# A change to a kernel

A Trainium2 kernel in raw Bass. Each change is traced through the code before it is run; then its result is given, and at the end why.

## The inputs

From the reference program:

~~~python
kernel_name = 'mk_gnn_preln_d2_gnn_r8_7c408c'
~~~

The reference program's inputs, by name, type and shape:

~~~text
x: float32 [6250, 256]
src: int32 [200000]
dst: int32 [200000]
edge_attr_64: float32 [200000, 64]
edge_type_16: int32 [200000]
edge_weight1: float32 [200000, 1]
L0_gnn_Wq: float32 [256, 256]
L0_gnn_Wk: float32 [256, 256]
L0_gnn_Wv: float32 [256, 256]
L0_gnn_W1: float32 [64, 256]
L0_gnn_b1: float32 [256]
L0_gnn_W2: float32 [256, 8]
L0_gnn_b2: float32 [8]
L0_gnn_Wo: float32 [256, 256]
L0_gnn_bo: float32 [256]
L1_gnn_weight: float32 [16, 256, 256]
L1_gnn_gate_weight: float32 [16, 256, 1]
~~~

## The kernel

This version passes the check below. Parts that the changes do not touch are left out, as marked.

~~~python
from contextlib import ExitStack
import concourse.bass as bass
from concourse import mybir
F32 = mybir.dt.float32
BF16 = mybir.dt.bfloat16
I32 = mybir.dt.int32
ALU = mybir.AluOpType
ACT = mybir.ActivationFunctionType
AX = mybir.AxisListType
P = 128
N, E, D, H, FE, RELS = 6250, 200000, 256, 8, 64, 16
HD = D // H
HD1 = HD + 1
BLOCKS = -(-N // P)
NPAD = BLOCKS * P
LAST_ROWS = N - (BLOCKS - 1) * P
GE = 2 * P
GROUPS = 16 * BLOCKS
FULL_GROUPS = E // GE
TAIL = E - FULL_GROUPS * GE
EPAD = GROUPS * GE
U = 4
STEPS = GROUPS + BLOCKS - 1
ITERS = STEPS // U
CHUNKS = GROUPS // U
TSTEPS = STEPS + U
TCOLS = 2 * TSTEPS
GCOLS = 2 * GROUPS
PADNODE = NPAD - 1
BIG = 1.0e30
EPS = 1.0e-5
Q32 = P // U
R = 8
CH = STEPS // R
KV = D + H * HD1
PENS = 770
LINE = 44
LINES = 160
WIN = 16 * (2 + 1 + 2 + U)
assert STEPS % (2 * R) == 0 and GROUPS % U == 0 and GROUPS * GE >= E and PADNODE >= N
def wait(eng, sem, value):
    if isinstance(value, int) and value <= 0:
        return
    eng.wait_ge(sem, value)
def hold(eng, sem, value, passed):
    eng.wait_ge(sem, value)
    eng.sem_inc(passed, 1)
def build(nc, x, src, dst, edge_attr, edge_type, edge_weight, wq, wk, wv, w1, b1, w2, b2, wo, bo,
          rel_w, gate_w, out):
    kv_d = nc.dram_tensor("kv_d", [NPAD, KV], F32, kind="Internal").ap()
    dstrow_d = nc.dram_tensor("dstrow_d", [TSTEPS, 2 * P], BF16, kind="Internal").ap()
    pens_d = nc.dram_tensor("pens_d", [TSTEPS, PENS], BF16, kind="Internal").ap()
    line_d = nc.dram_tensor("line_d", [1, CH, LINES], F32, kind="Internal").ap()
    src_d = nc.dram_tensor("src_d", [P, TCOLS], I32, kind="Internal").ap()
# ... lines 55 to 61 stand in the diff
            return ctx.enter_context(nc.sbuf_tensor(name, shape, dt))
        t = {}
        t["dst"] = sb("t_dst", [P, TCOLS])
        t["steps"] = sb("t_steps", [P, TSTEPS], I32)
        t["block"] = t["steps"][0:1, :]
        t["groups"] = t["steps"][32:33, :]
        t["gbase"] = t["steps"][64:65, 0:CH]
        t["iota"] = sb("t_iota", [P, P])
        t["node"] = sb("t_node", [P, 1])
        t["ident"] = sb("t_ident", [P, P])
        t["eps"] = sb("t_eps", [P, 1])
        t["one"] = sb("t_one", [P, 1])
        edge_tables(nc, t, src, dst, edge_type, edge_weight, dstrow_d, pens_d, line_d, src_d, rel_d, norm_d, past_d)
        with ExitStack() as att_ctx:
            att = att_ctx.enter_context(nc.sbuf_tensor("att", [P, BLOCKS, H, HD1], F32, side="right"))
            with nc.sbuf_tensor("q", [P, BLOCKS, D], F32) as q:
                node_projections(nc, t, q, att, x, wq, wk, wv, kv_d)
                attend(nc, t, q, att, edge_attr, w1, b1, w2, b2, kv_d, mlp_d, dstrow_d, pens_d, line_d, src_d)
            with nc.sbuf_tensor("x1", [P, BLOCKS, D], F32) as x1:
                messages(nc, t, att, x1, x, wo, bo, rel_w, gate_w, msg_d)
                att_ctx.close()
                message_sums(nc, t, x1, msg_d, rel_d, norm_d, past_d, out)
def phase(nc):
    ctx = ExitStack()
    sems = []
    def clear():
        nc.clear_and_free_semaphores(sems)
        nc.all_engine_barrier()
    ctx.callback(clear)
    def sb(name, shape, dt=F32):
        return ctx.enter_context(nc.sbuf_tensor(name, shape, dt))
    def ps(name, shape, dt=F32):
        return ctx.enter_context(nc.psum_tensor(name, shape, dt))
    def sem(name, n=None):
        if n is None:
            sems.append(nc.alloc_semaphore(name))
            return sems[-1]
        return [sem(f"{name}{i}") for i in range(n)]
    return ctx, sb, ps, sem
def edge_tables(nc, t, src, dst, edge_type, edge_weight, dstrow_d, pens_d, line_d, src_d, rel_d, norm_d, past_d):
    ctx, sb, ps, sem = phase(nc)
    J = -(-GROUPS // P)
    FULL_J = FULL_GROUPS // P
    REST = FULL_GROUPS - FULL_J * P
    PADROWS = GROUPS - FULL_J * P
    with ctx:
# ... lines 108 to 146 left out
        turned = [ps(f"turned{i}", [P, 512]) for i in range(4)]
        count = [ps(f"count{i}", [P, 512]) for i in range(2)]
        joint = [ps(f"joint{i}", [P, 512]) for i in range(2)]
# ... lines 150 to 185 left out
        def _(sp):
# ... lines 187 to 203 left out
            with nc.allow_non_contiguous_dma(reason="784 numbers"):
                sp.dma_start(past_d[:, 0:FULL_J * P].rearrange("a (j p) -> (a p) j", p=P), past[:, 0:FULL_J]).then_inc(stored, 16)
                sp.dma_start(past_d[:, FULL_J * P:GROUPS].rearrange("a p -> p a"), past[0:PADROWS, FULL_J:FULL_J + 1]).then_inc(stored, 16)
# ... lines 207 to 234 left out
        def _(pe):
# ... lines 236 to 246 left out
            for n, (f, to, half, k) in enumerate(jobs):
                if n >= 4:
                    pe.wait_ge(turned_taken if n >= 8 else dst_taken, n - 7 if n >= 8 else n - 3)
                if n < STEP_JOBS:
                    for i, (j, a, b) in enumerate(spans(half, BLOCKS - 1)):
                        rows = P if j < FULL_J else PADROWS
                        last = nc.tensor.matmul(turned[n % 4][:, a - half * HS:b - half * HS], f[0:rows, j, k::2], pick[0:rows, j, a:b],
                                                start=(i == 0), stop=(b == half * HS + HS), skip_group_check=True)
# ... lines 255 to 262 left out
            def on_line(to, half, column, shift, first, last):
                parts = [(j, max(a, j * P + shift), b) for j, a, b in spans(half, BLOCKS - 1 + shift) if max(a, j * P + shift) < b]
                for i, (j, a, b) in enumerate(parts):
                    rows = P if j < FULL_J else PADROWS
                    done = nc.tensor.matmul(to[0:1, a - half * HS:b - half * HS], column[0:rows, j:j + 1], pick[0:rows, j, a - shift:b - shift],
                                            start=(first and i == 0), stop=(last and i == len(parts) - 1), skip_group_check=True)
# ... lines 269 to 284 left out
        def _(act):
            for n, (f, to, half, k) in enumerate(jobs):
# ... lines 287 to 289 left out
                a, b = (half * HS, half * HS + HS) if n < STEP_JOBS else (half * HG, min(half * HG + HG, GROUPS))
# ... lines 291 to 300 left out
        def _(dve):
# ... lines 302 to 333 left out
            for half in range(2):
# ... lines 335 to 339 left out
                nc.vector.tensor_scalar(t["gbase"][:, c0:c1], count[half][64:65, R * c0 - a:HS:R][:, 0:c1 - c0], float(GROUPS - R), None, ALU.min)
# ... lines 341 to 370 left out
            nc.vector.tensor_scalar(base[:, :, :], step_of(grpf, 0)[:, :, 0:1], float(GROUPS - R), None, ALU.min)
# ... lines 372 to 384 left out
def blocks_loop(eng, body, last=BLOCKS):
# ... lines 386 to 392 left out
def node_projections(nc, t, q, att, x, wq, wk, wv, kv_d):
    ctx, sb, ps, sem = phase(nc)
# ... lines 395 to 401 left out
    with ctx:
# ... lines 403 to 411 left out
        turned = [ps(f"xT{i}", [P, 512]) for i in range(2)]
        qq = [ps(f"qq{i}", [P, 512]) for i in range(3)]
        kv = [ps(f"kv{i}", [P, 512]) for i in range(3)]
# ... lines 415 to 436 left out
        def _(sp):
            def load(i):
# ... lines 439 to 441 left out
                rows = x[bass.ds(i * (B * P), full * P), :].rearrange("(j p) d -> p j d", p=P)
# ... lines 443 to 450 left out
            def stores(i):
                for j in range(B):
                    n = B * i + j
                    sp.wait_ge(kv_ready, n + 1)
                    sp.dma_start(kv_d[bass.ds(n * P, P), :], kvo[:, j, :]).then_inc(kv_stored[j], 16)
# ... lines 456 to 471 left out
        def _(dve):
# ... lines 473 to 490 left out
            def iteration(i, more):
                for j in range(B):
                    if more:
# ... lines 494 to 497 left out
                        elif j == 2:
# ... lines 499 to 501 left out
                        elif j == 3:
                            aggregate(i + 1, (3, 4, 5, 6))
                        elif j == 5:
# ... lines 505 to 507 left out
                        elif j == 6:
# ... lines 509 to 522 left out
        def _(act):
            def root(i):
                act.wait_ge(mv_ready, B * (i + 1))
                nc.scalar.activation(std[:, :, :], mv[:, :, 1:2], ACT.Sqrt, bias=t["eps"][:, 0:1]).then_inc(std_ready, 1)
            def take_turned(n, j):
                act.wait_ge(turned_ready, n + 1)
                wait(act, proj_ready, n + 1 - BACK[j])
                nc.scalar.activation(hT[:, SLOT[j], :, :], turned[TURN[j]][:, 0:2 * P].rearrange("p (c n) -> p c n", c=2),
                                     ACT.Relu).then_inc(hT_ready, 1)
            def iteration(i, more):
                for j in range(B):
# ... lines 534 to 540 left out
                    nc.scalar.activation(q[:, bass.ds(n, 1), :].rearrange("p a d -> p (a d)"), qq[s][:, 0:D], ACT.Copy,
# ... lines 542 to 549 left out
            take_turned(0, 0)
            batches(act, iteration)
        @block.tensor
        def _(pe):
            def turn(n, j):
                pe.wait_ge(xn_ready, n + 1)
                wait(pe, hT_ready, n + 1 - TURN_BACK[j])
                for c in range(2):
                    last = nc.tensor.transpose(turned[TURN[j]][:, c * P:(c + 1) * P], xn[:, j, c * P:(c + 1) * P], t["ident"][:, :])
                last.then_inc(turned_ready, 1)
            def iteration(i, more):
                for j in range(B):
                    n = B * i + j
                    s = SLOT[j]
                    if j < B - 1 or more:
                        turn(n + 1, (j + 1) % B)
                    pe.wait_ge(hT_ready, n + 1)
                    wait(pe, kv_ready, n + 1 - BACK[j])
                    for c in range(2):
                        nc.tensor.matmul(qq[s][:, 0:D], hT[:, s, c, :], w[:, c, 0:D], start=(c == 0), stop=(c == 1))
                    for c in range(2):
                        last = nc.tensor.matmul(kv[s][:, :], hT[:, s, c, :], w[:, c, D:3 * D], start=(c == 0), stop=(c == 1))
                    last.then_inc(proj_ready, 1)
            pe.wait_ge(w_in, 48)
            turn(0, 0)
            batches(pe, iteration)
IN_RANGE = "counted on the chip: s - BLOCKS < group(s) <= s and below GROUPS, block(s) = s - group(s)"
def block_of(nc, eng, t, s):
    return nc.values_load(t["block"][0:1, bass.ds(s, 1)], engines=(eng.engine,), min_val=0, max_val=BLOCKS - 1,
                          skip_runtime_bounds_check_because=IN_RANGE)
IN_RANGE = "counted on the chip: s - BLOCKS < group(s) <= s and below GROUPS, block(s) = s - group(s)"
def block_of(nc, eng, t, s):
    return nc.values_load(t["block"][:, bass.ds(s, 1)], engines=(eng.engine,), min_val=0, max_val=BLOCKS - 1,
                          skip_runtime_bounds_check_because=IN_RANGE)
SLOTS = 2 * R
LATE = R + 3
PICKS = 4
HOTS2 = 2
PASSES = STEPS // SLOTS
def attend(nc, t, q, att, edge_attr, w1, b1, w2, b2, kv_d, mlp_d, dstrow_d, pens_d, line_d, src_d):
    ctx, sb, ps, sem = phase(nc)
    RH = R * H
    with ctx:
        w1s = sb("w1s", [P, D])
        w2s = sb("w2s", [P, 2, Q32])
        b1s = sb("b1s", [P, 2])
# ... lines 596 to 603 stand in the diff
        far_dst = sb("far_dst", [P, 2, P])
        onehot = sb("onehot", [P, HOTS2, 2, P])
        idx = sb("idx", [P, 2, 2 * R], I32)
# ... lines 607 to 613 stand in the diff
        less_head = sb("less_head", [RH, R, H])
        place = sb("place", [RH, R, H])
        firstmax = sb("firstmax", [1, H, R])
        fwd = sb("fwd", [RH, GE])
        top = sb("top", [RH, GE])
        lastmax = sb("lastmax", [1, H, R + 1])
        carried = sb("carried", [1, H, R + 1])
        onward = sb("onward", [1, H, R])
        before = sb("before", [1, RH])
        after = sb("after", [1, RH])
        newmax = sb("newmax", [1, H])
        fall = sb("fall", [1, H])
        first_node = sb("first_node", [1, P])
# ... lines 627 to 633 stand in the diff
        p_soft = ps("p_soft", [P, 512])
        p_score = p_soft[0:RH, 0:GE]
        p_back = p_soft[:, GE:GE + 2 * RH]
        p_line = p_soft[0:1, GE + 2 * RH:GE + 4 * RH]
        p_ends = p_soft[0:RH, GE + 2 * RH:GE + 2 * RH + 2]
        p_scale = p_soft[:, GE + 2 * RH + H:GE + 2 * RH + 2 * H]
        w_in = sem("w1_in")
        w2_cleared = sem("w2_cleared")
        cleared = sem("at_cleared")
# ... lines 643 to 650 stand in the diff
        dsts_in = sem("dsts_in", 2)
        idx_in = sem("kv_idx_in", 2)
        emlp_in = sem("emlp_in")
        pens_in = sem("pens_in")
        line_in = sem("line_in")
        shift_in = sem("shift_in")
        place_ready = sem("place_ready")
        gathered = sem("kv_in", SLOTS)
        far_ready = sem("far_ready")
        pick_ready = sem("pickT_ready")
        fard_ready = sem("fard_ready")
        hot_ready = sem("hot_ready")
        q_done = sem("q_done")
        prod_done = sem("prod_done")
        dots_done = sem("dots_done")
        score_done = sem("score_done")
        fwd_done = sem("fwd_done")
        top_done = sem("top_done")
        line_up = sem("line_up")
        link = sem("line_link")
        line_done = sem("line_done")
        line_down = sem("line_down")
        ends_link = sem("ends_link")
        drop_done = sem("drop_done")
        drop_turned = sem("drop_turned")
        scale_ready = sem("scale_ready")
        wgt_ready = sem("wgt_ready")
        weighed = sem("weighed")
        summed = sem("summed")
        added = sem("added")
        scaled = sem("scaled")
        pool_go = sem("at_pool_go")
        dve_go = sem("at_dve_go")
        pe_go = sem("at_pe_go")
        block = ctx.enter_context(nc.Block())
        acc = att[:, :, :, :].rearrange("p b h c -> p b (h c)")
        chunks = edge_attr[0:FULL_GROUPS * GE, :].rearrange("(g p k) f -> p g (k f)", p=P, k=2)
        def first(i):
            return isinstance(i, int) and i == 0
        def passes(eng, body):
            body(0)
            with eng.Fori(1, CHUNKS // 4 - 2) as i:
                body(i)
            for i in range(CHUNKS // 4 - 2, PASSES + 1):
                body(i)
        def is_step(s):
            return not isinstance(s, int) or 0 <= s < STEPS
        def is_chunk(c):
            return not isinstance(c, int) or 0 <= c < CH
        def is_quad(m):
            return not isinstance(m, int) or 0 <= m < CHUNKS
        @block.sync
        def _(sp):
            def load_dsts(i, pair):
                if not first(i):
                    sp.wait_ge(pick_ready, U * i + 2 * pair + 2 - U)
                two = dstrow_d[bass.ds(U * i + 2 * pair, 2), :].rearrange("(a s) e -> a (s e)", a=1)
                sp.dma_start(dsts[:, 2 * pair:2 * pair + 2, :].rearrange("p s e -> p (s e)"),
                             two.to_broadcast([P, 4 * P])).then_inc(dsts_in[pair], 16)
            def load_idx(c, half):
                if not (isinstance(c, int) and c < 2):
                    sp.wait_ge(prod_done, R * (c - 1))
                sp.dma_start(idx[:, half, :], src_d[:, bass.ds(2 * R * c, 2 * R)]).then_inc(idx_in[half], 16)
            def load_ef(m):
                if not first(m):
                    sp.wait_ge(ef_turned, m)
                if isinstance(m, int) and m == CHUNKS - 1:
                    g = U * m
                    sp.dma_start(raw[:, 0:FULL_GROUPS - g, :], chunks[:, g:FULL_GROUPS, :]).then_inc(ef_in, 16)
                    sp.dma_start(raw[0:TAIL // 2, FULL_GROUPS - g, :],
                                 edge_attr[FULL_GROUPS * GE:E, :].rearrange("(p k) f -> p (k f)", k=2)).then_inc(ef_in, 16)
                else:
# ... lines 723 to 729 stand in the diff
                    sp.wait_ge(score_done, c)
# ... lines 731 to 737 stand in the diff
                    sp.wait_ge(drop_done, c)
                sp.dma_start(pens[:, :], pens_d[bass.ds(R * c, R), :].unsqueeze(1).to_broadcast([R, H, PENS])).then_inc(pens_in, 16)
                sp.dma_start(line[:, :], line_d[:, bass.ds(c, 1), 0:LINES - R].rearrange("a c e -> a (c e)")).then_inc(line_in, 16)
            def body(i):
                for v in range(U):
                    m = U * i + v
                    if is_step(U * m + U):
                        load_dsts(m + 1, 0)
# ... lines 746 to 758 stand in the diff
            for k in range(2):
                sp.dma_start(w1s[k * FE:(k + 1) * FE, :], w1[:, :]).then_inc(w_in, 16)
            with nc.allow_non_contiguous_dma(reason="256 numbers"):
                sp.dma_start(b1s[:, :], b1.rearrange("(c p) -> p c", p=P)).then_inc(w_in, 16)
                sp.wait_ge(w2_cleared, 2)
                for half in range(2):
                    sp.dma_start(w2s[:, half, 0:Q32:Q32 // H], w2[half * P:(half + 1) * P, :]).then_inc(w_in, 16)
                for g in range(U):
# ... lines 767 to 774 stand in the diff
        def _(pool):
            def body(i):
                for u in range(SLOTS):
                    if not is_step(SLOTS * i + u):
                        return
                    half = u // R
                    if u % R == 0:
                        hold(pool, idx_in[half], 16 * (i + 1), pool_go)
                    if not first(i):
                        hold(pool, summed, SLOTS * i + u + 1 - SLOTS, pool_go)
                    for k in range(2):
                        c = 2 * (u % R) + k
                        pool.indirect_dma_start(rows[:, u, k, :], None, kv_d[:, :],
                                                bass.IndirectOffsetOnAxis(idx[:, half, c:c + 1], 0)).then_inc(gathered[u], 16)
            pool.memset(w2s[:, :, :], 0.0).then_inc(w2_cleared, 1)
            pool.memset(b2s[:, :], 0.0).then_inc(w2_cleared, 1)
            pool.memset(lastmax[:, :, 0:1], -BIG).then_inc(cleared, 1)
            pool.memset(after[:, :], -BIG).then_inc(cleared, 1)
            for h in range(H):
                pool.memset(less_head[:, :, h:h + 1], -float(h)).then_inc(cleared, 1)
            passes(pool, body)
        @block.scalar
        def _(act):
# ... lines 798 to 814 stand in the diff
                    act.wait_ge(dsts_in[u // 2], 16 * (n + 1))
                if not first(s):
                    act.wait_ge(pick_ready, s)
                nc.scalar.activation(far_node[:, :], dsts[:, u, :], ACT.Abs, scale=-1.0, bias=t["node"][:, 0:1]).then_inc(far_ready, 1)
            def pick(s, u):
                act.wait_ge(far_ready, s + 1)
                if not (isinstance(s, int) and s < PICKS):
                    act.wait_ge(q_done, s + 1 - PICKS)
                nc.scalar.activation(pickT[:, u, :], far_node[:, :], ACT.Relu, scale=-1.0,
                                     bias=t["one"][:, 0:1]).then_inc(pick_ready, 1)
            def measure_dst(s):
                if not first(s):
                    act.wait_ge(hot_ready, s)
                for k in range(2):
                    nc.scalar.activation(far_dst[:, k, :], t["iota"][:, :], ACT.Abs, scale=-1.0,
                                         bias=t["dst"][:, bass.ds(2 * s + k, 1)]).then_inc(fard_ready, 1)
            def hot(s, x):
                act.wait_ge(fard_ready, 2 * s + 2)
                if not (isinstance(s, int) and s < HOTS2):
                    act.wait_ge(summed, s + 1 - HOTS2)
                nc.scalar.activation(onehot[:, x, :, :], far_dst[:, :, :], ACT.Relu, scale=-1.0,
                                     bias=t["one"][:, 0:1]).then_inc(hot_ready, 1)
            def weights(c, x):
                act.wait_ge(drop_turned, c + 1)
                if not first(c):
                    act.wait_ge(scaled, c)
                nc.scalar.activation(scale[:, :], p_scale, ACT.Exp).then_inc(scale_ready, 1)
                if not (isinstance(c, int) and c < 2):
                    act.wait_ge(weighed, R * (c - 1))
                nc.scalar.activation(wgt[:, x, :, :, :].rearrange("p k r h -> p k (r h)"),
                                     p_back.rearrange("p (k e) -> p k e", k=2), ACT.Exp).then_inc(wgt_ready, 1)
            def body(i):
                for u in range(SLOTS):
                    s = SLOTS * i + u
                    m = U * i + u // U
                    c = 2 * i + u // R - 1
                    if is_step(s + 3):
# ... lines 852 to 864 stand in the diff
                        hot(s - LATE, (u - LATE) % HOTS2)
                    if u % R == 3 and is_chunk(c):
                        weights(c, (u // R - 1) % 2)
            for s in range(3):
                measure(s, s, 0)
# ... lines 870 to 904 stand in the diff
                pe.wait_ge(pick_ready, s + 1)
                if not (isinstance(s, int) and s < 2):
                    pe.wait_ge(prod_done, s - 1)
                for k in range(2):
                    last = nc.tensor.matmul(p_q[u % 2][:, k * D:(k + 1) * D], pickT[:, u % PICKS, k * P:(k + 1) * P],
# ... lines 910 to 916 stand in the diff
                    hold(pe, wgt_ready, c, pe_go)
# ... lines 918 to 925 stand in the diff
                nc.tensor.transpose(p_line[:, RH:2 * RH], top[:, GE - 1:GE], t["ident"][0:RH, 0:RH]).then_inc(line_up, 1)
            def down(c):
                hold(pe, line_done, c + 1, pe_go)
                nc.tensor.transpose(p_ends[:, 0:1], before[:, :], t["ident"][0:1, 0:1])
                nc.tensor.transpose(p_ends[:, 1:2], after[:, :], t["ident"][0:1, 0:1])
                nc.tensor.matmul(p_scale, first_node[:, :], fall[:, :], start=True, stop=True).then_inc(line_down, 1)
            def turn_drop(c):
                hold(pe, drop_done, c + 1, pe_go)
                for k in range(2):
                    last = nc.tensor.transpose(p_back[:, k * RH:(k + 1) * RH], fwd[:, k::2], t["ident"][0:RH, 0:RH])
                last.then_inc(drop_turned, 1)
            def add_up(s, u):
                pe.wait_ge(hot_ready, s + 1)
                pe.wait_ge(weighed, s + 1)
                if not (isinstance(s, int) and s < 2):
                    pe.wait_ge(added, s - 1)
                for k in range(2):
                    last = nc.tensor.matmul(sums[u % 2][:, 0:KV - D], onehot[:, u % HOTS2, k, :], rows[:, u % SLOTS, k, D:KV],
                                            start=(k == 0), stop=(k == 1))
                last.then_inc(summed, 1)
            def body(i):
                for u in range(SLOTS):
                    s = SLOTS * i + u
                    m = U * i + u // U
                    c = 2 * i + u // R - 1
                    if is_step(s + 1):
                        select(s + 1, u + 1)
                    if is_chunk(c) and u % R < 4:
                        if u % R == 0:
                            score(c, (u // R - 1) % 2)
                        elif u % R == 1:
                            up(c)
                        elif u % R == 2:
# ... lines 959 to 974 stand in the diff
            pe.wait_ge(w_in, WIN)
            turn_ef(0)
# ... lines 977 to 984 stand in the diff
            def dot(s, u, n, x):
                dve.wait_ge(q_done, s + 1)
                dve.wait_ge(gathered[u], 32 * (n + 1))
                if not first(s):
                    dve.wait_ge(dots_done, s)
                nc.vector.tensor_tensor(prod[:, :, :], p_q[u % 2][:, :].rearrange("p (k d) -> p k d", k=2), rows[:, u, :, 0:D],
                                        ALU.mult).then_inc(prod_done, 1)
                dve.wait_ge(prod_done, s + 1)
                if u % R == 0 and not (isinstance(s, int) and s < 2 * R):
                    dve.wait_ge(score_done, n * 2 + u // R - 1)
                nc.vector.tensor_reduce(dots[:, x, :, u % R, :], prod[:, :, :].rearrange("p k (h c) -> p k h c", h=H),
                                        AX.X, ALU.add).then_inc(dots_done, 1)
            def scans(c):
                hold(dve, score_done, c + 1, dve_go)
                hold(dve, pens_in, 16 * (c + 1), dve_go)
                if not first(c):
                    hold(dve, drop_turned, c, dve_go)
                nc.vector.tensor_tensor_scan(fwd[:, :], pens[:, 0:GE], p_score, -BIG, ALU.add, ALU.max).then_inc(fwd_done, 1)
                hold(dve, fwd_done, c + 1, dve_go)
                nc.vector.tensor_tensor_scan(top[:, ::-1], pens[:, 1:GE + 1][:, ::-1], fwd[:, ::-1], -BIG, ALU.add, ALU.max).then_inc(top_done, 1)
            LINKS = 9
            def chain(c, s0):
                def linked(n, scan=False):
                    if scan:
                        hold(dve, link, LINKS * c + n, dve_go)
                    else:
                        dve.wait_ge(link, LINKS * c + n)
                flat = lambda x: x[:, :, :].rearrange("a h r -> a (h r)")
                by_head = lambda x: x.rearrange("a (r h) -> a h r", h=H)
                pen = lambda x, w: line[:, x:x + w].unsqueeze(1).to_broadcast([1, H, w])
                hold(dve, line_in, 16 * (c + 1), dve_go)
                dve.wait_ge(line_up, c + 1)
                nc.vector.tensor_copy(lastmax[:, :, 1:R + 1], by_head(p_line[:, RH:2 * RH])).then_inc(link, 1)
                nc.vector.tensor_copy(firstmax[:, :, :], by_head(p_line[:, 0:RH])[:, :, ::-1]).then_inc(link, 1)
                nc.vector.tensor_scalar(first_node[:, :], t["iota"][0:1, :], t["dst"][0:1, bass.ds(2 * s0, 1)], None,
                                        ALU.is_equal).then_inc(link, 1)
                linked(1, True)
                nc.vector.tensor_tensor_scan(flat(carried), line[:, 0:H * (R + 1)], flat(lastmax), -BIG, ALU.add, ALU.max).then_inc(link, 1)
                linked(2, True)
                nc.vector.tensor_tensor_scan(flat(onward), line[:, H * (R + 1):H * (2 * R + 1)], flat(firstmax), -BIG, ALU.add, ALU.max).then_inc(link, 1)
                linked(4)
                nc.vector.tensor_tensor(by_head(before[:, :]), carried[:, :, 0:R], pen(136, R), ALU.add).then_inc(link, 1)
                nc.vector.tensor_copy(lastmax[:, :, 0:1], carried[:, :, R:R + 1]).then_inc(link, 1)
                linked(5)
                nc.vector.tensor_tensor(by_head(after[:, :])[:, :, 0:R - 1], onward[:, :, R - 2::-1], pen(144, R - 1),
                                        ALU.add).then_inc(link, 1)
# ... lines 1031 to 1034 left out
            def put(c):
                dve.wait_ge(shift_in, 16 * (c + 1))
                if not first(c):
                    dve.wait_ge(score_done, c)
                nc.vector.scalar_tensor_tensor(out=place[:, :, :], in0=shift[:, :].unsqueeze(2).to_broadcast([RH, R, H]),
                                               scalar=t["node"][0:RH, 0:1], in1=less_head[:, :, :], op0=ALU.subtract,
                                               op1=ALU.is_equal).then_inc(place_ready, 1)
            def drop(c):
# ... lines 1043 to 1051 left out
                nc.vector.tensor_tensor(fwd[:, :], p_score, top[:, :], ALU.subtract).then_inc(drop_done, 1)
# ... lines 1053 to 1057 left out
            def rescale(s, c):
                b = block_of(nc, dve, t, s)
                dve.wait_ge(scale_ready, c + 1)
                if not first(s):
                    dve.wait_ge(added, s)
                to = att[:, bass.ds(b, 1), :, :].rearrange("p b h c -> p (b h) c")
                nc.vector.tensor_tensor(to, to, scale[:, :].unsqueeze(2).to_broadcast([P, H, HD1]), ALU.mult).then_inc(scaled, 1)
            def add(s, u, c):
# ... lines 1066 to 1069 left out
                if not first(s):
                    dve.wait_ge(added, s)
                to = acc[:, bass.ds(b, 1), :]
                nc.vector.tensor_tensor(to, to, sums[u % 2][:, 0:KV - D].unsqueeze(1), ALU.add).then_inc(added, 1)
            def body(i):
                for u in range(SLOTS):
# ... lines 1076 to 1081 left out
                    if is_chunk(c) and u % R < 3:
                        if u % R == 0:
                            scans(c)
                        elif u % R == 1:
# ... lines 1086 to 1101 left out
GTURNS = GROUPS // RING
# ... lines 1103 to 1106 left out
assert STEPS % RING == 0 and GROUPS % RING == 0 and TSTEPS >= STEPS
def messages(nc, t, att, x1, x, wo, bo, rel_w, gate_w, msg_d):
    ctx, sb, ps, sem = phase(nc)
    QUARTERS = 4
    with ctx:
# ... lines 1112 to 1129 left out
        p_oT = ps("p_oT", [P, 512])
        p_o = ps("p_o", [P, 512])
        p_xT = ps("p_xT", [P, 512])
        p_g = ps("p_g", [P, 512])
        p_m = [ps(f"p_m{i}", [P, 512]) for i in range(4)]
# ... lines 1135 to 1170 left out
        def _(sp):
            def load(b, s, n, rows=P):
                wait(sp, x1_ready, b - 1)
                sp.dma_start(xin[0:rows, s, :], x[bass.ds(b * P, rows), :]).then_inc(x_in[s], 16)
            def store(b):
                for q in range(QUARTERS):
# ... lines 1177 to 1179 left out
                    sp.dma_start(table[bass.ds(b * P, P), 4 * q:4 * q + 4, :], msg[:, 4 * q:4 * q + 4, :]).then_inc(msg_stored[q], 16)
# ... lines 1181 to 1215 left out
        def _(dve):
            def normalise(b, s, n):
                a = att[:, bass.ds(b, 1), :, :].rearrange("p b h c -> p (b h) c")
# ... lines 1219 to 1223 left out
            def residual(b, s, n):
                to = x1[:, bass.ds(b, 1), :].rearrange("p b d -> p (b d)")
# ... lines 1226 to 1232 left out
            def layer_norm(b, s, n):
                to = x1[:, bass.ds(b, 1), :].rearrange("p b d -> p (b d)")
# ... lines 1235 to 1260 left out
        def _(act):
# ... lines 1262 to 1264 left out
            def root(b, s, n):
                act.wait_ge(ln_link, 3 * b + 2)
                nc.scalar.activation(std[:, :], mv[:, 1:2], ACT.Sqrt, bias=t["eps"][:, 0:1]).then_inc(std_ready, 1)
            def take_hT(b, s, n):
                act.wait_ge(xT_done, b + 1)
                nc.scalar.activation(hT[:, s, :, :], p_xT[:, 0:2 * P].rearrange("p (c n) -> p c n", c=2), ACT.Relu).then_inc(hT_ready, 1)
# ... lines 1271 to 1358 left out
def group_sums(nc, t, x1, msg_d, rel_d, norm_d, past_d, agg, out):
    ctx, sb, ps, sem = phase(nc)
    with ctx:
# ... lines 1362 to 1365 left out
        past = sb("m_past", [1, GROUPS], I32)
        sums = [ps(f"m_sums{i}", [P, 512]) for i in range(BANKS)]
# ... lines 1368 to 1387 left out
        def _(pool):
            def body(i):
                for u in range(RING):
# ... lines 1391 to 1394 left out
                    for k in range(2):
                        c = 2 * (u % 2) + k
                        pool.indirect_dma_start(rows[:, u, k, :], None, msg_d[:, :],
                                                bass.IndirectOffsetOnAxis(idx[:, u // 2, c:c + 1], 0)).then_inc(gathered[u], 16)
            turns(pool, body, GTURNS)
        @block.sync
        def _(sp):
            def free(g):
                done = nc.values_load(past[:, bass.ds(g, 1)], engines=(sp.engine,), min_val=1, max_val=STEPS,
                                      skip_runtime_bounds_check_because=IN_RANGE)
                hold(sp, summed, done & 1023, freed)
            def body(i):
                for v in range(PAIRS_IN_RING):
# ... lines 1408 to 1411 left out
                    sp.dma_start(idx[:, v, :], rel_d[:, bass.ds(2 * g, 4)]).then_inc(idx_in[v], 16)
# ... lines 1413 to 1415 left out
                    elif v == 0:
# ... lines 1417 to 1428 left out
        def _(act):
            def body(i):
                for u in range(RING):
                    g = RING * i + u
                    act.wait_ge(gathered[u], 32 * (i + 1))
                    for k in range(2):
                        last = nc.scalar.activation(rows[:, u, k, :], rows[:, u, k, :], ACT.Copy, scale=norm[:, bass.ds(2 * g + k, 1)])
# ... lines 1436 to 1439 left out
        def _(pe):
            def body(i):
                for u in range(RING):
                    s = RING * i + u
                    groups = nc.values_load(t["groups"][:, bass.ds(s, 1)], engines=(pe.engine,), min_val=1, max_val=GROUPS,
# ... lines 1445 to 1449 left out
                    for k in range(2):
                        last = nc.tensor.matmul(sums[u % BANKS][:, 0:D], onehot[:, u % HOTS, k, :],
                                                rows[:, bass.ds((groups + RING - 1) & (RING - 1), 1), k, :].rearrange("p a d -> p (a d)"),
# ... lines 1453 to 1456 left out
        def _(dve):
            def prepare(i, u):
# ... lines 1459 to 1461 left out
                nc.vector.tensor_tensor(onehot[:, u % HOTS, :, :], t["iota"][:, :].unsqueeze(1).to_broadcast([P, 2, P]),
                                        t["dst"][:, bass.ds(2 * s, 2)].unsqueeze(2).to_broadcast([P, 2, P]),
                                        ALU.is_equal).then_inc(onehot_ready, 1)
            def add(s, u):
# ... lines 1466 to 1469 left out
                to = agg[:, bass.ds(b, 1), :]
                nc.vector.tensor_tensor(to, to, sums[u % BANKS][:, 0:D].unsqueeze(1), ALU.add).then_inc(added, 1)
                if isinstance(s, int) and s >= GROUPS - 1:
                    leave(s - GROUPS + 1, s)
# ... lines 1474 to 1497 left out
def kernel(**inputs):
# ... lines 1499 to 1504 left out
    for name in _INS:
        a = _np.ascontiguousarray(inputs[name])
        arrays[f"in_{name}_dram"] = a
        args.append(nc.dram_tensor(f"in_{name}_dram", a.shape, _mybir.dt.from_np(a.dtype), kind="ExternalInput").ap())
    args.append(nc.dram_tensor("out_0_dram", (N, D), F32, kind="ExternalOutput").ap())
# ... lines 1510 to 1512 left out
~~~

## The check

Each version is built for the chip and then run in the instruction-level simulator with its race detector on. The run must end, and the outputs must be finite and agree with the reference within bounds. A version can fail by a data race, a semaphore race, a deadlock, NaN or inf, wrong values, a read of memory that it has not written, or a refusal by the build. The simulator fills memory that was never written with NaN and refuses most reads of bytes that still belong to an earlier tile.

## Change 1, to the kernel above

~~~diff
--- before.py
+++ after.py
@@ -55,7 +55,7 @@
     rel_d = nc.dram_tensor("rel_d", [P, GCOLS], I32, kind="Internal").ap()
     norm_d = nc.dram_tensor("norm_d", [P, GCOLS], F32, kind="Internal").ap()
     past_d = nc.dram_tensor("past_d", [1, GROUPS], I32, kind="Internal").ap()
-    mlp_d = nc.dram_tensor("mlp_d", [GROUPS * H, GE], F32, kind="Internal").ap()
+    mlp_d = nc.dram_tensor("mlp_d", [GROUPS * 2 * H, P], F32, kind="Internal").ap()
     msg_d = nc.dram_tensor("msg_d", [RELS * NPAD, D], F32, kind="Internal").ap()
     with ExitStack() as ctx:
         def sb(name, shape, dt=F32):
@@ -596,8 +596,8 @@
         b2s = sb("b2s", [P, 1])
         raw = sb("ef_raw", [P, U, P])
         efT = sb("efT", [P, U, P])
-        hid = sb("hid", [P, 2, U, P])
-        mlp = sb("mlp", [P, P, 2])
+        hid = sb("hid", [P, 2, 2, 2, P])
+        mlp = sb("mlp", [P, 2, P])
         dsts = sb("dsts", [P, U, 2 * P], BF16)
         far_node = sb("far_node", [P, 2 * P])
         pickT = sb("pickT", [P, PICKS, 2 * P])
@@ -607,7 +607,7 @@
         rows = sb("kv_rows", [P, SLOTS, 2, KV])
         prod = sb("prod", [P, 2, D])
         dots = sb("dots", [P, 2, 2, R, H])
-        emlp = sb("emlp", [RH, GE])
+        emlp = sb("emlp", [RH, 2, P])
         pens = sb("pens", [RH, PENS], BF16)
         line = sb("line", [1, LINES - R])
         shift = sb("shift", [RH, R])
@@ -627,7 +627,9 @@
         ends = sb("ends", [RH, 2])
         wgt = sb("wgt", [P, 2, 2, R, H])
         scale = sb("scale", [P, H])
-        p_hid = [ps(f"p_hid{i}", [P, 512]) for i in range(2)]
+        hid_banks = ps("p_hid", [P, 1024])
+        p_hid = [hid_banks[:, 0:512], hid_banks[:, 512:1024]]
+        both = hid_banks[:, :].rearrange("p (k e) -> p k e", k=2)
         p_mlp = ps("p_mlp", [P, 512])
         p_q = [ps(f"p_q{i}", [P, 512]) for i in range(2)]
         sums = [ps(f"sums{i}", [P, 512]) for i in range(2)]
@@ -643,8 +645,8 @@
         ef_in = sem("ef_in")
         ef_turned = sem("ef_turned")
         efT_ready = sem("efT_ready")
-        hid_done = sem("hid_done", 2)
-        hid_ready = sem("hid_ready", 2)
+        hid_done = sem("hid_done")
+        hid_ready = sem("hid_ready")
         mlp_done = sem("mlp_done")
         mlp_taken = sem("mlp_taken")
         mlp_stored = sem("mlp_stored")
@@ -723,7 +725,8 @@
                     sp.dma_start(raw[:, :, :], chunks[:, bass.ds(U * m, U), :]).then_inc(ef_in, 16)
             def store_mlp(m):
                 sp.wait_ge(mlp_taken, m + 1)
-                sp.dma_start(mlp_d[bass.ds(U * H * m, U * H), :], mlp[0:P:Q32 // H, :, :].rearrange("r p k -> r (p k)")).then_inc(mlp_stored, 16)
+                sp.dma_start(mlp_d[bass.ds(2 * U * H * m, 2 * U * H), :].rearrange("(j r) e -> r j e", j=2),
+                             mlp[0:P:Q32 // H, :, :]).then_inc(mlp_stored, 16)
             def load_chunk(c, quads):
                 sp.wait_ge(mlp_stored, 16 * quads)
                 if not first(c):
@@ -731,7 +734,9 @@
                     sp.wait_ge(place_ready, c)
                 g = nc.values_load(t["gbase"][:, bass.ds(c, 1)], engines=(sp.engine,), min_val=0, max_val=GROUPS - R,
                                    skip_runtime_bounds_check_because=IN_RANGE)
-                sp.dma_start(emlp[:, :], mlp_d[bass.ds(H * g, RH), :]).then_inc(emlp_in, 16)
+                rows_of = mlp_d[bass.ds(2 * H * g, 2 * RH), :].rearrange("(r k h) e -> k r h e", k=2, h=H)
+                for k in range(2):
+                    sp.dma_start(emlp[:, k, :], rows_of[k]).then_inc(emlp_in, 16)
                 sp.dma_start(shift[:, :], line_d[:, bass.ds(c, 1), LINES - R:LINES].rearrange("a c e -> (a c) e")
                              .to_broadcast([RH, R])).then_inc(shift_in, 16)
                 if not first(c):
@@ -746,13 +751,13 @@
                         load_dsts(m + 1, 1)
                     if v % 2 == 0 and is_chunk(2 * i + v // 2 + 1):
                         load_idx(2 * i + v // 2 + 1, (v // 2 + 1) % 2)
+                    if is_quad(m + 2):
+                        load_ef(m + 2)
+                    if is_quad(m):
+                        store_mlp(m)
                     if v % 2 == 1 and is_chunk(2 * i + v // 2):
                         quads = m + 1 if not isinstance(m, int) else min(m + 1, CHUNKS)
                         load_chunk(2 * i + v // 2, quads)
-                    if is_quad(m + 3):
-                        load_ef(m + 3)
-                    if is_quad(m + 1):
-                        store_mlp(m + 1)
             load_idx(0, 0)
             for pair in range(2):
                 load_dsts(0, pair)
@@ -767,8 +772,6 @@
                     sp.dma_start(b2s[g * Q32:(g + 1) * Q32:Q32 // H, :], b2.rearrange("(h a) -> h a", a=1)).then_inc(w_in, 16)
             load_ef(0)
             load_ef(1)
-            store_mlp(0)
-            load_ef(2)
             passes(sp, body)
             sp.wait_ge(mlp_stored, 16 * CHUNKS)
         @block.gpsimd
@@ -798,17 +801,16 @@
             def take_ef(m):
                 act.wait_ge(ef_turned, m + 1)
                 nc.scalar.activation(efT[:, :, :], p_hid[0][:, :].rearrange("p (g e) -> p g e", g=U), ACT.Copy).then_inc(efT_ready, 1)
-            def take_hidden(m, half):
-                act.wait_ge(hid_done[half], m + 1)
-                for k in range(2):
-                    nc.scalar.activation(hid[:, k, :, :], p_hid[k][:, :].rearrange("p (g e) -> p g e", g=U), ACT.Relu,
-                                         bias=b1s[:, half:half + 1]).then_inc(hid_ready[half], 1)
+            def take_hidden(pair):
+                act.wait_ge(hid_done, pair + 1)
+                for half in range(2):
+                    nc.scalar.activation(hid[:, half, :, :, :].rearrange("p k g e -> p k (g e)"), both[:, :, half * GE:(half + 1) * GE], ACT.Relu,
+                                         bias=b1s[:, half:half + 1]).then_inc(hid_ready, 1)
             def take_mlp(m):
                 act.wait_ge(mlp_done, m + 1)
                 if not first(m):
                     act.wait_ge(mlp_stored, 16 * m)
-                nc.scalar.activation(mlp[:, :, :].rearrange("r p k -> r k p"),
-                                     p_mlp[:, 0:2 * P].rearrange("r (k p) -> r k p", k=2),
+                nc.scalar.activation(mlp[:, :, :], p_mlp[:, 0:2 * P].rearrange("r (j p) -> r j p", j=2),
                                      ACT.Identity, bias=b2s[:, :]).then_inc(mlp_taken, 1)
             def measure(s, u, n):
                 if u % 2 == 0:
@@ -852,13 +854,12 @@
                         measure(s + 3, (u + 3) % U, m + (u % U + 3) // U)
                     if is_step(s - LATE):
                         measure_dst(s - LATE)
-                    if is_quad(m + 1):
-                        if u % U < 2:
-                            take_hidden(m + 1, u % U)
-                        elif u % U == 2:
-                            take_mlp(m + 1)
-                    if u % U == 3 and is_quad(m + 2):
-                        take_ef(m + 2)
+                    if u % U == 0 and is_quad(m + 1):
+                        take_ef(m + 1)
+                    if u % U == 1 and is_quad(m):
+                        take_mlp(m)
+                    if u % 2 == 1 and is_quad(m + 1):
+                        take_hidden(2 * (m + 1) + u % U // 2)
                     if is_step(s + 3):
                         pick(s + 3, (u + 3) % PICKS)
                     if is_step(s - LATE):
@@ -870,35 +871,40 @@
                 pick(s, s)
             act.wait_ge(w_in, WIN)
             take_ef(0)
-            take_hidden(0, 0)
-            take_hidden(0, 1)
-            take_mlp(0)
-            take_ef(1)
+            take_hidden(0)
+            take_hidden(1)
             passes(act, body)
         @block.tensor
         def _(pe):
             def turn_ef(m):
                 pe.wait_ge(ef_in, 16 * (m + 1) if not (isinstance(m, int) and m == CHUNKS - 1) else 16 * (CHUNKS + 1))
+                if not first(m):
+                    pe.wait_ge(hid_ready, 4 * m)
                 for g in range(U):
                     last = nc.tensor.transpose(p_hid[0][:, g * P:(g + 1) * P], raw[:, g, :], t["ident"][:, :])
                 last.then_inc(ef_turned, 1)
-            def hidden(m, half):
-                if half == 0:
+            def hidden(m, j):
+                if j == 0:
                     pe.wait_ge(efT_ready, m + 1)
-                for k in range(2):
-                    last = nc.tensor.matmul(p_hid[k][:, :], w1s[k * FE:(k + 1) * FE, half * P:(half + 1) * P],
-                                            efT[k * FE:(k + 1) * FE, :, :], start=True, stop=True)
-                last.then_inc(hid_done[half], 1)
-            def mlp_out(m, half):
-                if half == 0 and not first(m):
+                if not (first(m) and j == 0):
+                    pe.wait_ge(hid_ready, 4 * m + 2 * j)
+                for half in range(2):
+                    for k in range(2):
+                        last = nc.tensor.matmul(p_hid[k][:, half * GE:(half + 1) * GE], w1s[k * FE:(k + 1) * FE, half * P:(half + 1) * P],
+                                                efT[k * FE:(k + 1) * FE, 2 * j:2 * j + 2, :], start=True, stop=True)
+                last.then_inc(hid_done, 1)
+            def mlp_out(m, j):
+                if j == 0 and not first(m):
                     pe.wait_ge(mlp_taken, m)
-                pe.wait_ge(hid_ready[half], 2 * m + 2)
-                for k in range(2):
-                    for g in range(U):
-                        last = nc.tensor.matmul(p_mlp[g * Q32:(g + 1) * Q32, k * P:(k + 1) * P], w2s[:, half, :],
-                                                hid[:, k, g, :], start=(half == 0 and k == 0), stop=(half == 1),
-                                                skip_group_check=True)
-                if half == 1:
+                pe.wait_ge(hid_ready, 4 * m + 2 * j + 2)
+                for half in range(2):
+                    for g in range(2):
+                        for k in range(2):
+                            c = 2 * g + k
+                            last = nc.tensor.matmul(p_mlp[c * Q32:(c + 1) * Q32, j * P:(j + 1) * P], w2s[:, half, :],
+                                                    hid[:, half, k, g, :], start=(half == 0), stop=(half == 1),
+                                                    skip_group_check=True)
+                if j == 1:
                     last.then_inc(mlp_done, 1)
             def select(s, u):
                 b = block_of(nc, pe, t, s)
@@ -910,7 +916,7 @@
                                             q[:, bass.ds(b, 1), :], start=True, stop=True)
                 last.then_inc(q_done, 1)
             def score(c, x):
-                pe.wait_ge(emlp_in, 16 * (c + 1))
+                pe.wait_ge(emlp_in, 32 * (c + 1))
                 hold(pe, place_ready, c + 1, pe_go)
                 hold(pe, dots_done, R * (c + 1), pe_go)
                 if not first(c):
@@ -918,8 +924,10 @@
                 for k in range(2):
                     nc.tensor.matmul(p_score[:, k::2], dots[:, x, k, :, :].rearrange("p r h -> p (r h)"), t["ident"][:, :],
                                      start=(k == 0), stop=False, skip_group_check=True)
-                nc.tensor.matmul(p_score, place[:, :, :].rearrange("g r h -> g (r h)"), emlp[:, :], start=False, stop=True,
-                                 skip_group_check=True).then_inc(score_done, 1)
+                for k in range(2):
+                    last = nc.tensor.matmul(p_score[:, k::2], place[:, :, :].rearrange("g r h -> g (r h)"), emlp[:, k, :],
+                                            start=False, stop=(k == 1), skip_group_check=True)
+                last.then_inc(score_done, 1)
             def up(c):
                 hold(pe, top_done, c + 1, pe_go)
                 nc.tensor.transpose(p_line[:, 0:RH], top[:, 0:1], t["ident"][0:RH, 0:RH])
@@ -959,16 +967,14 @@
                             down(c)
                         else:
                             turn_drop(c)
-                    if is_quad(m + 1):
-                        if u % U == 0:
-                            hidden(m + 1, 0)
-                        elif u % U == 1:
-                            mlp_out(m + 1, 0)
-                            hidden(m + 1, 1)
-                        elif u % U == 2:
-                            mlp_out(m + 1, 1)
-                    if u % U == 2 and is_quad(m + 2):
-                        turn_ef(m + 2)
+                    if u % U == 0 and is_quad(m + 1):
+                        turn_ef(m + 1)
+                    if u % U == 1 and is_quad(m):
+                        mlp_out(m, 1)
+                    if u % U == 3 and is_quad(m + 1):
+                        mlp_out(m + 1, 0)
+                    if u % 2 == 1 and is_quad(m + 1):
+                        hidden(m + 1, u % U // 2)
                     if is_step(s - LATE - 1):
                         add_up(s - LATE - 1, u - LATE - 1)
             select(0, 0)
@@ -977,8 +983,6 @@
             hidden(0, 0)
             mlp_out(0, 0)
             hidden(0, 1)
-            mlp_out(0, 1)
-            turn_ef(1)
             passes(pe, body)
         @block.vector
         def _(dve):
~~~

### Trace

1. The hunks in order:
   - `mlp_d` becomes [12544, 128] (784·16 rows).
   - `hid` is re-shaped (half, k, g, e), `mlp` to [P, 2, P], `emlp` to [64, 2, 128].
   - `p_hid` becomes two slices of one [P, 1024] PSUM tensor, with a view `both`.
   - `hid_done` and `hid_ready` become single semaphores.
   - SP: `store_mlp` and the emlp load in `load_chunk` get new layouts. `load_ef(m + 2)` and `store_mlp(m)` move before `load_chunk`. Two prologue calls go.
   - ACT: `take_hidden(pair)`, `take_mlp` and their places in the body change.
   - PE: `turn_ef`, `hidden`, `mlp_out`, `score`, the body and the prologue change.

2. Constants: BLOCKS 49, GROUPS 784, STEPS 832, CHUNKS 196, CH 104, RH 64. PSUM holds p_hid 2 banks, p_mlp 1, p_q 2, sums 2, p_soft 1: 8 of 8, as before. SBUF shapes keep their element counts (hid 1024, mlp 256, emlp 256 per partition), so space does not move.

3. Does the data land where it is read? `turn_ef` leaves (k f) on partitions and (g, p) on columns. `hidden(m, j)` writes `p_hid[k][:, half * GE:(half + 1) * GE]` from `efT[k*FE.., 2*j:2*j+2, :]`: 256 columns, inside one bank. ACT copies `both[:, :, half*GE:...]` (k, 256) into `hid[:, half]` (k, g·e): equal shapes. `mlp_out` puts c = 2g+k in quadrant c, columns j·128. The store maps row r = 8c+h and j to DRAM row 64m + 32j + 16g + 8k + h = 16·(4m+2j+g) + 8k + h. The load splits `"(r k h) e -> k r h e"` from row 16g, which is row 16r+8k+h. They agree. The last base 776 ends at 16·776+128 = 12544, the table's end.

4. Is a source `rows_of[k]` of shape [8, 8, 128] accepted for `emlp[:, k, :]` of [64, 128]? The retained load of `pens[:, :]` ([64, 770]) from `to_broadcast([R, H, PENS])` has the same grouping, and a DMA moves elements in order. The destination takes its partitions from dim 0. Accepted.

5. PSUM bits in `mlp_out`. For j=0, half=0, each quadrant c receives a `start` matmul. Half=1 comes later with `start` false, and only other quadrants are written between them. The Trainium skill (PSUM) says a first matmul clears bits over bank × quadrants and leaves the data. So j=1's start clears bits over j=0's finished columns, whose values remain. The same holds for `hidden`: half=1 starts in the bank that holds half=0's finished columns. In `hidden`, k=0 always writes bank 0 from rows 0–63, and k=1 always bank 1 from rows 64–127, so the two row tiles never share a bank.

6. PSUM bits in `score`. The dots matmul k=0 starts, clearing all bits of p_soft's quadrants 0–1 and setting those of even columns; k=1 overwrites odd columns and sets theirs. Both emlp matmuls, on `p_score[:, k::2]`, then add. Column 2p+k receives emlp[k][p], matching dots. Even columns never carry `stop=True`. Could that be refused? `skip_group_check=True` is set, and `on_line` in edge_tables likewise stops only its last column range. The skill says the stop flag has no observable effect.

7. `hid_ready` rises 2 per pair, pair = 2m+j. `hidden(m, j)` waits 4m+2j, meaning all earlier pairs are taken, so neither bank is overwritten unread. `mlp_out(m, j)` waits 4m+2j+2, its own pair. `turn_ef(m)` waits 4m, so bank 0 is free. Values: turn_ef(1) 4, hidden(1,0) 4, mlp_out(1,0) 6, hidden(1,1) 6, mlp_out(1,1) 8, turn_ef(195) 780. One increment, `hid_done`, per `hidden`; ACT waits pair+1.

8. Can ACT overwrite the single `hid` while PE still reads it? `take_hidden(p+1)` waits `hid_done` p+2 from `hidden` p+1. PE order is hidden(0,0), mlp_out(0,0), hidden(0,1); in the body at u%4==1, `mlp_out(m, 1)` precedes `hidden(m + 1, 0)`, and at u%4==3, `mlp_out(m + 1, 0)` precedes `hidden(m + 1, 1)`. The TensorE page states that matmuls complete in program order, so the increment covers the earlier reads. Likewise `efT`: `take_ef(m+1)` waits turn_ef(m+1) at u%4==0, issued after hidden(m,1). And hidden's first half waits `efT_ready`, covering the ACT read of bank 0.

9. `p_mlp` and `mlp`: mlp_out(m,0) waits `mlp_taken` m; take_mlp(m) waits `mlp_done` m+1 and `mlp_stored` 16m. store_mlp(m) waits `mlp_taken` m+1. At most one store is in flight, so `mlp_stored` is unambiguous. All 196 stores are issued, the last at m=195, which feeds the final wait on 16·196.

10. `raw` has one slot: load_ef(m+2) waits ef_turned m+2, i.e. turn_ef(m+1). Prologue: load_ef(0), then load_ef(1) waits for turn_ef(0), which PE reaches after select(0,0) and w_in. The w_in loads lie earlier on SP. At m=0 load_ef(2) waits for turn_ef(1) at PE step 0. The tail load m=195 is issued at m=193 in the unrolled part and waits 16·197 on PE.

11. Deadlock by step. In quad m, PE step 4m does turn_ef(m+1) after hid_ready 4(m+1), given at ACT step 4m−1 or in the prologue. ACT take_ef(m+1) at 4m follows it. PE at 4m+1: mlp_out(m,1), hidden(m+1,0); ACT: take_mlp(m), take_hidden. PE at 4m+3: mlp_out(m+1,0) needs ACT's two from 4m+1. ACT's weights at u%8==3 come after take_hidden, whose PE partner follows `turn_drop(c)` but precedes add_up, so DVE's need of `wgt_ready` does not block it.

12. SP in that chain: at m=2c+1, store_mlp(m) needs ACT step 8c+5; load_chunk(c) then waits mlp_stored 16(2c+2) and score(c−1) from PE step 8c. score(c) comes at PE step 8c+8. load_dsts(m+1), needed at ACT step 4m+1, stands first in SP's iteration m; before it lie only waits on earlier steps. take_mlp(m) needs store_mlp(m−1), in SP iteration m−1 before its load_chunk. No cycle appears. Moving the store before load_chunk is needed here, as quads is m+1.

13. DRAM order: chunk c reads groups up to 8c+7, covered by 2c+2 quads; later stores touch groups from 8c+8. `emlp_in` rises by 32 per chunk; the next loads wait `score_done` c, posted by the last emlp matmul, so the count and the overwrite are both ordered.

14. Legality: ACT reads two banks in one instruction, which the Advanced page allows on trn2; PE writes neither until hid_ready. Some DVE body lines are left out, but the diff does not alter them. Riskiest access: the single `hid` refilled every two steps, closed by mlp_out preceding hidden on PE. The forecast is a pass.

Verdict before the run: it passes the check (chance of passing: 88 in 100).

### Result

The version passed the check. It also gave the right result on a Trainium2 chip.

## Why change 1 passed

A near version failed with a data race:

~~~text
PsumBankConflict: PSUM bank conflict (core 0): PE WRITE(p_hid) and the earlier Activation READ(p_hid) both use PSUM bank 0, partitions 0-31, and nothing orders them: the earlier instruction is Activation instruction #240 and engine PE is only synchronized with Activation instructions through #239.
Prior Instruction I-2966 : ACT Activation out=[dt.float32@hid_set+512:[[1024, 128], [1, 512]]] in=[dt.float32@p_hid_set+256:[[1024, 128], [512, 2], [1, 256]], dt.float32@b1s_set+1:[[2, 128], [1, 1]], 1, 0] func=ActivationFunctionType.Relu  update:S[hid_ready]++1
[cut]
~~~

From that version to this one:

~~~diff
--- before.py
+++ after.py
@@ -880,5 +880,5 @@
                 pe.wait_ge(ef_in, 16 * (m + 1) if not (isinstance(m, int) and m == CHUNKS - 1) else 16 * (CHUNKS + 1))
                 if not first(m):
-                    pe.wait_ge(hid_ready, 4 * m - 1)
+                    pe.wait_ge(hid_ready, 4 * m)
                 for g in range(U):
                     last = nc.tensor.transpose(p_hid[0][:, g * P:(g + 1) * P], raw[:, g, :], t["ident"][:, :])
~~~

`take_hidden` raises `hid_ready` twice per pair, four per quad; each of its activations reads `both`, hence bank 0 and bank 1 of `p_hid`. `turn_ef(m)` writes the four transposes over all 512 columns of bank 0. Its only other wait is on `ef_in`, so `pe.wait_ge(hid_ready, 4 * m)` alone orders it after the last read of quad m−1.

The near version waited for `4 * m - 1`: at m=1, 3 instead of 4. The missing increment is that of the second pair's `half` = 1 activation. The message fits: instruction #240 writes `hid_set+512` (half 1), reads `p_hid_set+256` with `[512, 2], [1, 256]` (columns 256–511 of both banks), and PE is synchronized only through #239. The printed message cuts the PE write's id, but the only line that differs is the wait in `turn_ef`, and `hidden`, the other writer of bank 0, waits for even counts that end on a whole pair, so the write is a `turn_ef` transpose.

The deciding rule is in the PSUM skill page and the message: two engines on one bank × quadrant need an order, even at different columns. Here transposes g=2 and g=3 also overwrite the columns being read.

The other reuse holds: `mlp_out(m, 1)` precedes `hidden(m + 1, 0)` on PE, so `hid_done` also covers the earlier reads of `hid`. The printed version ran right on the chip; the near version on a chip is not run.

The trace in hindsight. Step 7 decided it: `turn_ef(m)` waits 4m, with 4 at m=1 and 780 at m=195, which is exactly two increments per pair over all earlier pairs. Step 14 named the `hid` refill as riskiest; the near run tested the bank 0 wait that step 7 had already closed. The result settles step 4, where acceptance of the [8, 8, 128] source for [64, 128] rested on a retained load, and step 6, where even columns carry no `stop=True`. Step 12 did not name the waits of `load_chunk` on `place_ready` and `drop_done`, whose place in the vector body stands in left-out lines; the run ended without deadlock.

To carry over. When a reused PSUM bank is guarded by a count, recount how many increments one trip gives and check that the next writer waits for the last of them, taking a read through a two-bank view as a read of each bank.
